# A change to a kernel

A Trainium2 kernel in raw Bass for eight cores. Each change is traced through the code before it is run; then its result is given, and at the end why.

## The inputs

From the reference program:

~~~python
kernel_name = 'mk_macaron_d1_jaxref_1024_bb3f45'
def setup_inputs(seed: int = 0):
    np.random.seed(seed)
    _w = jnp.asarray
    def _L0_attn_setup():
        import jax, jax.numpy as jnp
        import numpy as np
        B, S, E, H = (4, 4096, 1024, 16)
        D = E // H
        def _xavier(key, out_f, in_f):
            lim = float(np.sqrt(6.0 / (in_f + out_f)))
            return jax.random.uniform(key, (out_f, in_f), jnp.float32, -lim, lim)
        def _feature_map(t):
            return jax.nn.elu(t) + 1.0
        key = jax.random.key(seed)
        ks = jax.random.split(key, 9)
        x = jax.random.normal(ks[0], (B, S, E), jnp.float32)
        Wq = _xavier(ks[1], E, E)
        Wk = _xavier(ks[2], E, E)
        Wv = _xavier(ks[3], E, E)
        Wo = _xavier(ks[4], E, E)
        bq = jnp.zeros((E,), jnp.float32)
        bk = jnp.zeros((E,), jnp.float32)
        bv = jnp.zeros((E,), jnp.float32)
        bo = jnp.zeros((E,), jnp.float32)
        return {'x': x, 'Wq': Wq, 'bq': bq, 'Wk': Wk, 'bk': bk, 'Wv': Wv, 'bv': bv, 'Wo': Wo, 'bo': bo}
    _L0_attn_in = _L0_attn_setup()
    def _L0_ffn_setup():
        import jax, jax.numpy as jnp
        import numpy as np
        DIM = 1024
        MOE_HID = 512
        SHARED_HID = 2048
        N_EXPERTS = 16
        TOP_K = 2
        NORM_TOPK_PROB = True
        key = jax.random.key(seed)
        ks = jax.random.split(key, 9)
        s = 0.02
        x = jax.random.normal(ks[0], (2, 1024, DIM), dtype=jnp.float32)
        Wg = jax.random.normal(ks[1], (N_EXPERTS, DIM), dtype=jnp.float32) * s
        We_gate = jax.random.normal(ks[2], (N_EXPERTS, MOE_HID, DIM), dtype=jnp.float32) * s
        We_up = jax.random.normal(ks[3], (N_EXPERTS, MOE_HID, DIM), dtype=jnp.float32) * s
        We_down = jax.random.normal(ks[4], (N_EXPERTS, DIM, MOE_HID), dtype=jnp.float32) * s
        Ws_gate = jax.random.normal(ks[5], (SHARED_HID, DIM), dtype=jnp.float32) * s
        Ws_up = jax.random.normal(ks[6], (SHARED_HID, DIM), dtype=jnp.float32) * s
        Ws_down = jax.random.normal(ks[7], (DIM, SHARED_HID), dtype=jnp.float32) * s
        Wsg = jax.random.normal(ks[8], (1, DIM), dtype=jnp.float32) * s
        return {'x': x, 'Wg': Wg, 'We_gate': We_gate, 'We_up': We_up, 'We_down': We_down, 'Ws_gate': Ws_gate, 'Ws_up': Ws_up, 'Ws_down': Ws_down, 'Wsg': Wsg}
    _L0_ffn_in = _L0_ffn_setup()
    _d = {
        "L0_attn_x": _L0_attn_in["x"],
        "L0_attn_Wq": _L0_attn_in["Wq"],
        "L0_attn_bq": _L0_attn_in["bq"],
        "L0_attn_Wk": _L0_attn_in["Wk"],
        "L0_attn_bk": _L0_attn_in["bk"],
        "L0_attn_Wv": _L0_attn_in["Wv"],
        "L0_attn_bv": _L0_attn_in["bv"],
        "L0_attn_Wo": _L0_attn_in["Wo"],
        "L0_attn_bo": _L0_attn_in["bo"],
        "L0_ffn_Wg": _L0_ffn_in["Wg"],
        "L0_ffn_We_gate": _L0_ffn_in["We_gate"],
        "L0_ffn_We_up": _L0_ffn_in["We_up"],
        "L0_ffn_We_down": _L0_ffn_in["We_down"],
        "L0_ffn_Ws_gate": _L0_ffn_in["Ws_gate"],
        "L0_ffn_Ws_up": _L0_ffn_in["Ws_up"],
        "L0_ffn_Ws_down": _L0_ffn_in["Ws_down"],
        "L0_ffn_Wsg": _L0_ffn_in["Wsg"],
    }
    _x0 = _d["L0_attn_x"]
    _d["L0_attn_x"] = jax.random.normal(jax.random.fold_in(jax.random.key(seed), 1), (8, 2048, 1024), dtype=_x0.dtype)
    del _x0
    return _d
~~~

## The kernel

This version passes the check below. Parts that the changes do not touch are left out, as marked.

~~~python
import numpy as np
from contextlib import ExitStack
import concourse.bass as bass
import concourse.mybir as mybir
from concourse.bass_utils import run_bass_kernel_spmd
F32 = mybir.dt.float32
BF16 = mybir.dt.bfloat16
I32 = mybir.dt.int32
AF = mybir.ActivationFunctionType
ALU = mybir.AluOpType
AX = mybir.AxisListType
D = 1024
T = 2048
NTT = T // 128
NC = D // 128
NEXP = 16
HID = 512
SHID = 2048
NSTR = 3
NR = 48
PER = NR // NSTR
LN_EPS = 1e-5
Z_EPS = 1e-6
FFN1, FFN2 = 0, 1
NYP = (4, 8)
LN_F1, LN_AT, LN_F2 = 0, 1, 2
LN_GRP = (4, 2, 4)
LN_G0 = (0, 4, 12)
SCRATCH = 4096
class Plan:
    def __init__(self, lead, tail):
        self.units = []
        for m in lead.replace(" ", ""):
            if m == "S":
                i = sum(u[0] == "S" for u in self.units)
                self.units.append(("S", i // 4, i % 4))
            else:
                self.units.append(("R", sum(u[0] == "R" for u in self.units), 0))
        self.units += [("S", g, b) for g, b in tail]
        self.S = {(u[1], u[2]): n for n, u in enumerate(self.units) if u[0] == "S"}
        self.R = {u[1]: n for n, u in enumerate(self.units) if u[0] == "R"}
        self.first = {self.S[7, b]: self.S[6, b] for b in range(4)} if len(tail) == 8 else {}
        self.G0, self.D0, self.A0, self.hslot, self.cons = [], [], [], [], []
        g = d = a = i = 0
        for n, u in enumerate(self.units):
            self.G0.append(g)
            self.D0.append(d)
            self.A0.append(a)
            self.hslot.append(i % 2)
            g += 2 if u[0] == "S" else 1
            i += u[0] == "S"
            if u[0] == "R":
                self.cons += [("y", u[1] * 2 + o + 1) for o in range(2)]
                d += 2
            elif n not in self.first.values():
                self.cons += [("add", a + o + 1) for o in range(8)]
                d += 8
                a += 8
        if len(tail) == 8:
            for n, u in enumerate(self.units):
                if u[0] == "S" and u[1] >= 6:
                    self.hslot[n] = {(6, 0): 0, (6, 1): 1, (7, 0): 2, (7, 1): 3,
                                     (6, 2): 0, (7, 2): 2, (6, 3): 1, (7, 3): 3}[u[1], u[2]]
        self.n_g, self.n_d = g, d
        self.rows = {}
        for k in range(NR):
            self.rows.setdefault(self.R[max(k - 1, 0)] - 1, []).append(k)
P = [Plan("SSSS SSSS SS RRSRRSRRR SRSRRSRRSRRR SRSRRSRRSRRR SRRSRRRSRRRSRRRR SRRSRRRSRRRSRRRRR",
          [(7, 0), (7, 1), (7, 2), (7, 3)]),
     Plan("SSSS SSSS SS RRS RRRS RRRS RRRS RRRS RRRS RRRS RRRS RRRS RRRS RRRS RRRS RRRRS RRRRS RRRRR",
          [(6, 0), (6, 1), (7, 0), (7, 1), (6, 2), (7, 2), (6, 3), (7, 3)])]
NU = len(P[0].units)
N_G = P[0].n_g
N_D = P[0].n_d
COMBINE = [
    {(P[0].S[7, 2], 4): [0], (P[0].S[7, 3], 2): [1], (P[0].S[7, 3], 4): [2]},
    {(P[1].S[7, 0], 4): [0], (P[1].S[7, 1], 2): [1], (P[1].S[7, 1], 4): [2, 3], (P[1].S[6, 2], 2): [4],
     (P[1].S[6, 2], 4): [5, 6], (P[1].S[7, 2], 4): [7, 8], (P[1].S[6, 3], 2): [9], (P[1].S[6, 3], 4): [10, 11],
     (P[1].S[7, 3], 4): [12, 13]},
]
AUX = {
    FFN1: {(P[0].S[0, b], 0): [("lg", b)] for b in range(4)},
    FFN2: {(P[1].S[0, 0], 0): [("ln", 10)], (P[1].S[0, 0], 1): [("ln", 11)], (P[1].S[0, 0], 2): [("lg", 2)],
           **{(P[1].S[0, 1], j): [("ln", 12 + j)] for j in range(4)},
           (P[1].S[0, 2], 0): [("lg", 3)]},
}
for _b in range(3):
    for _j in range(4):
        AUX[FFN1].setdefault((P[0].S[0, _b], _j), []).append(("ln", 4 * _b + 4 + _j))
for _f in (FFN1, FFN2):
    AUX[_f][P[_f].S[1, 0], 3] = [("rank", 0)]
    AUX[_f][P[_f].S[1, 3], 1] = [("idx", 0)]
LG_UNIT = {FFN1: {P[0].S[0, b]: b for b in range(4)}, FFN2: {P[1].S[0, 0]: 2, P[1].S[0, 2]: 3}}
def build():
    nc = bass.Bass("TRN2", target_bir_lowering=False, dynamic_dma_scratch_size=SCRATCH)
    x_in = nc.dram_tensor("x_in", [T, D], F32, kind="ExternalInput")
    Wa = nc.dram_tensor("Wa", [4, 128, NC * D], F32, kind="ExternalInput")
    bq_c = nc.dram_tensor("bq_c", [128, NC], F32, kind="ExternalInput")
    b_r = nc.dram_tensor("b_r", [3, D], F32, kind="ExternalInput")
    wg_c = nc.dram_tensor("wg_c", [128, NC * 17], F32, kind="ExternalInput")
    We = [nc.dram_tensor(f"We{c}", [NEXP * 128, 4096], F32, kind="ExternalInput") for c in range(3)]
    Ws = nc.dram_tensor("Ws", [8 * 128, 6144], F32, kind="ExternalInput")
    out = nc.dram_tensor("out", [T, D], F32, kind="ExternalOutput")
    xnd = nc.dram_tensor("xnd", [T, D], BF16)
    ypair = nc.dram_tensor("ypair", [2 * T, D], F32)
    with ExitStack() as ctx:
        top = [(nc.sbuf_base + 31) // 32 * 32]
        def sb(name, shape, dtype, at=None):
            n = int(np.prod(shape[1:])) * (2 if dtype == BF16 else 4)
            off = top[0] if at is None else at
            if at is None:
                top[0] = off + (n + 31) // 32 * 32
            return nc.alloc_sbuf_tensor_at(name, shape, dtype, offset=off)
        def sem(name):
            return ctx.enter_context(nc.semaphore(name))
        x_sb = sb("x_sb", [128, NTT, D], F32)
        xnT = sb("xnT", [128, NC, T], BF16)
        o_w3 = top[0]
        wst = [sb(f"wst{s}", [128, 3, 4096], BF16) for s in range(NSTR)]
        o_sl = top[0]
        slab = sb("slab", [128, 3, 2048], BF16)
        o_hts = top[0]
        hTs = sb("hTs", [128, 2, 2, 512], BF16)
        o_sg = top[0]
        sg = sb("sg", [128, 2, 512], BF16)
        o_y = top[0]
        y = [sb(f"y{j}", [128, D], F32) for j in range(3)]
        o_xg = top[0]
        xg = [sb(f"xg{j}", [128, D], BF16) for j in range(3)]
        xgT = sb("xgT", [128, 3, NC, 128], BF16)
        o_h = top[0]
        h_r = sb("h_r", [128, 512], BF16)
        hT_r = sb("hT_r", [128, 4, 128], BF16)
        ident = sb("ident", [128, 128], BF16)
        upper = sb("upper", [128, 128], BF16)
        ones = sb("ones", [128, 128], BF16)
        wg = sb("wg", [128, NC, 17], BF16)
        tri = sb("tri", [128, 16, 16], BF16)
        c16 = sb("c16", [128, 16], F32)
        io48 = sb("io48", [128, 48], F32)
        io128 = sb("io128", [128, 128], BF16)
        tp1 = sb("tp1", [128, 16], F32)
        pcol = sb("pcol", [128, 1], F32)
        eps = sb("eps", [128, 1], F32)
        neg1 = sb("neg1", [128, 1], F32)
        bqs = sb("bqs", [128, NC], F32)
        wts = sb("wts", [128, 3, NTT], F32)
        thz = sb("thz", [128, NTT], F32)
        thd = sb("thd", [128, NTT], F32)
        dm = sb("dm", [128, NTT], F32)
        gat = sb("gat", [128, NR], I32)
        sca = sb("sca", [128, NR], I32)
        wli = sb("wli", [128, NR], I32)
        bst = sb("bst", [128, 4, 12], F32)
        mv = sb("mv", [128, NTT, 2], F32)
        sd = sb("sd", [128, NTT], F32)
        rs = sb("rs", [128, NTT], F32)
        nb = sb("nb", [128, NTT], F32)
        den = sb("den", [128, 2, 16], F32)
        KVb = sb("KVb", [128, 8, 130], BF16)
        L17 = sb("L17", [128, NTT, 17], F32)
        o_w2 = o_w3 + 2 * 24576
        slab1 = sb("slab1", [128, 3, 2048], BF16, o_w2)
        hTx = sb("hTx", [128, 2, 2, 512], BF16, o_xg + 8192)
        xn = [sb(f"xn{j}", [128, D], BF16, o_y + 2048 * j) for j in range(4)]
        yp = [sb(f"yp{j}", [128, 2, D], F32, at) for j, at in enumerate(
            (o_xg, o_w2 + 16384, o_w3, o_w3 + 8192, o_w3 + 16384, o_w3 + 24576,
             o_w3 + 32768, o_w3 + 40960))]
        wo = sb("wo", [128, NC, D], BF16, o_w3)
        wq = sb("wq", [128, NC, D], BF16, o_w3 + 16384)
        wv = sb("wv", [128, NC, D], BF16, o_w3 + 32768)
        wk = sb("wk", [128, NC, D], BF16, o_w3 + 49152)
        bk2 = sb("bk2", [2, D], BF16, o_y + 8192)
        bvr = sb("bvr", [1, D], BF16, o_y + 10240)
        Vp = [sb(f"Vp{j}", [128, 16, 65], BF16, o_sl + 4096 + 2080 * j) for j in range(2)]
        Ks = sb("Ks", [128, 2, D], BF16, o_hts)
        ek = sb("ek", [128, 2, 512], BF16, o_sg)
        eq = sb("eq", [128, 2, 512], BF16, o_hts)
        rq = sb("rq", [128, 2, 512], BF16, o_hts + 2048)
        Ob = sb("Ob", [128, 16, 64], BF16, o_sg)
        QT = [sb("QT0", [128, NC, 512], BF16, o_xg), sb("QT1", [128, NC, 512], BF16, o_w2 + 16384)]
        OT = sb("OT", [128, 2, NC, 128], BF16, o_w2 + 12288)
        bor = sb("bor", [1, D], BF16, o_h)
        Aoh = sb("Aoh", [128, 32, 128], BF16, o_y)
        Bf = sb("Bf", [128, 32, 3, 48], BF16, o_y + 8192)
        gt1 = sb("gt1", [128, 16, 16], F32, o_y + 17408)
        gt2 = sb("gt2", [128, 16, 16], F32, o_y + 18432)
        cmp = sb("cmp", [128, 48, 16], BF16, o_y + 17408)
        oh1 = sb("oh1", [128, 16, 16], F32, o_y + 19456)
        oh2 = sb("oh2", [128, 16, 16], F32, o_y + 20480)
        M = sb("M", [128, 16, 16], BF16, o_y + 21504)
        ixs = sb("ixs", [128, 3, 48], F32, o_y + 22016)
        gv = sb("gv", [128, 4, 16], F32, o_y + 22592)
        gs = sb("gs", [128, 3, 32], F32, o_y + 22848)
        gj = sb("gj", [128, 3, 48], F32, o_y + 23232)
        pb = [ctx.enter_context(nc.psum_tensor(f"pb{i}", [128, 512], F32)) for i in range(8)]
        pT6 = pb[6][:, :].bitcast(BF16)
        pT7 = pb[7][:, :].bitcast(BF16)
        s_x = [sem(f"x_loaded{t}") for t in range(NTT)]
        s_c = sem("bq_loaded")
        s_wg = sem("wg_loaded")
        s_xnd = [sem(f"xn_stored{j}") for j in range(4)]
        s_w = [[sem(f"w{s}{c}_loaded") for c in range(3)] for s in range(NSTR)]
        s_sl = [sem(f"slab_loaded{c}") for c in range(3)]
        s_sl1 = [sem(f"slab1_loaded{c}") for c in range(3)]
        s_ga = [sem(f"rows_gathered{j}") for j in range(4)]
        s_sc = [sem(f"y_scattered{j}") for j in range(3)]
        s_yp = [sem(f"ypair_loaded{j}") for j in range(8)]
        s_wa = [sem(f"attn_w_loaded{j}") for j in range(4)]
        s_bk = [sem("k_bias_loaded"), sem("v_bias_loaded")]
        s_bo = sem("o_bias_loaded")
        s_out = [sem(f"out_stored{j}") for j in range(2)]
        p_set = sem("pool_consts")
        p_at = sem("attn_rows_set")
        p_xg = sem("rows_zeroed")
        e_ln = sem("xn_transposed")
        e_lg = sem("logits_done")
        e_rk = sem("ranks_done")
        e_ix = sem("slots_inverted")
        e_x = sem("rows_transposed")
        e_g = sem("gate_mm")
        e_u = sem("up_mm")
        e_h = sem("h_transposed")
        e_d = sem("down_mm")
        e_k = sem("k_mm")
        e_v = sem("v_mm")
        e_kv = sem("kv_mm")
        e_q = sem("q_mm")
        e_nm = sem("num_mm")
        e_ot = sem("o_transposed")
        e_wo = sem("wo_mm")
        a_sq = sem("std_done")
        a_xn = sem("xn_done")
        a_ln = sem("xnT_copied")
        a_tz = sem("tanh_z")
        a_td = sem("tanh_d")
        a_sg = sem("silu_done")
        a_xt = sem("xgT_copied")
        a_y = sem("y_copied")
        a_ek = sem("k_exp")
        a_v = sem("v_copied")
        a_eq = sem("q_exp")
        a_rq = sem("q_relu")
        a_ot = sem("oT_copied")
        d_st = sem("ln_stats")
        d_mv = sem("ln_moments")
        d_rc = sem("ln_recip")
        d_rs = sem("ln_scales")
        d_lc = sem("logits_copied")
        d_sig = sem("sig_done")
        d_g = sem("gate_steps")
        d_h = sem("h_done")
        d_ht = sem("hT_copied")
        d_ad = sem("x_plus_shared")
        d_c0 = sem("x_plus_first")
        d_cb = sem("x_plus_second")
        d_k = sem("k_features")
        d_kb = sem("kv_block_steps")
        d_q = sem("q_features")
        d_den = sem("den_steps")
        d_o = sem("o_scaled")
        d_at = sem("x_plus_attn")
        block = ctx.enter_context(nc.Block())
        NGATE = 50
        G_M, G_TH, G_WL, G_W, G_AB, G_IX = 12, 13, 25, 36, 43, 50
        CONSTS = 14
        def xcol(kc, t0, n):
            return xnT[:, kc, t0:t0 + n]
        def lg_ap(bank, b):
            return pb[bank][:, b * 68:(b + 1) * 68]
        def lg_bank(f, b):
            return 6 if f == FFN2 and b < 2 else 7
        def sw(f, k):
            return 16 * (f * PER + k // NSTR + 1)
        def sl_count(f, g):
            return 16 * (f * 7 + (1 if g == 0 else g))
        def yp_count(f, t):
            return t // 4 + 1 if f == FFN1 else (4 if t % 8 < 4 else 0) + t // 8 + 1
        def slot(j):
            return j % 4
        def slab_of(f, g):
            return slab1 if g == 1 or (f == FFN2 and g == 7) else slab
        def hid(f, n, hc):
            j = P[f].hslot[n]
            return hTs[:, j, hc, :] if j < 2 else hTx[:, j - 2, hc, :]
        @block.tensor
        def _(e):
            def ln_tile(l, t):
                i = l * NTT + t
                e.wait_ge(a_xn, i + 1)
                e.wait_ge(a_ln, i)
                for kc in range(NC):
                    m = e.transpose(pT6[:, kc * 128:(kc + 1) * 128], xn[slot(t)][:, kc * 128:(kc + 1) * 128],
                                    ident[:, :])
                m.then_inc(e_ln, 1)
            def logits(f, b):
                l = LN_F1 if f == FFN1 else LN_F2
                e.wait_ge(a_ln, l * NTT + 4 * b + 4)
                e.wait_ge(d_lc, f * 4 + b)
                bank = lg_bank(f, b)
                for t in range(4 * b, 4 * b + 4):
                    for kc in range(NC):
                        m = e.matmul(pb[bank][:, t * 17:(t + 1) * 17], xcol(kc, t * 128, 128), wg[:, kc, :],
                                     start=(kc == 0), stop=(kc == NC - 1))
                m.then_inc(e_lg, 1)
            def rank(f):
                e.wait_ge(d_g, f * NGATE + G_M)
                e.wait_ge(d_lc, f * 4 + 4)
                e.matmul(pb[7][:, 0:256], upper[:, :], M[:, :, :].rearrange("p t e -> p (t e)"),
                         start=True, stop=False, skip_group_check=True)
                for t in range(NTT):
                    m = e.matmul(pb[7][:, (t + 1) * 16:272], ones[:, :],
                                 bass.AP(M, t * 16, [[256, 128], [0, NTT - t], [1, 16]]),
                                 start=False, stop=(t == NTT - 1), skip_group_check=True)
                m.then_inc(e_rk, 1)
            def invert(f):
                e.wait_ge(d_g, f * NGATE + G_AB)
                for kt in range(32):
                    n = 96 if kt < 16 else 144
                    m = e.matmul(pb[7][:, 0:n], Aoh[:, kt, :],
                                 Bf[:, kt, :, :].rearrange("p a j -> p (a j)")[:, 0:n],
                                 start=(kt == 0), stop=(kt == 31), skip_group_check=True)
                m.then_inc(e_ix, 1)
            def aux(f, n, j):
                for kind, a in AUX[f].get((n, j), []):
                    if kind == "ln":
                        ln_tile(LN_F1 if f == FFN1 else LN_F2, a)
                    elif kind == "lg":
                        logits(f, a)
                    elif kind == "rank":
                        rank(f)
                    else:
                        invert(f)
            def rows_T(f, n):
                for k in P[f].rows.get(n, []):
                    if k == 0:
                        e.wait_ge(a_ln, (NTT if f == FFN1 else 3 * NTT))
                    e.wait_ge(a_xt, f * NR + k)
                    e.wait_ge(s_ga[k % 3], 16 * (f * 16 + k // 3 + 1))
                    for kc in range(NC):
                        m = e.transpose(pT6[:, kc * 128:(kc + 1) * 128], xg[k % 3][:, kc * 128:(kc + 1) * 128],
                                        ident[:, :])
                    m.then_inc(e_x, 1)
# ... lines 344 to 354 left out
            def down_s(f, n, o0, o1):
                if n < 0 or P[f].units[n][0] != "S" or n in P[f].first.values():
                    return
                parts = [P[f].first[n], n] if n in P[f].first else [n]
                e.wait_ge(d_h, f * N_G + P[f].G0[n] + 2)
                for p in parts:
# ... lines 361 to 373 left out
            def down_r(f, n):
# ... lines 375 to 379 left out
                for o in range(2):
                    q = P[f].D0[n] + o
                    drained(f, q)
                    for kc in range(4):
                        m = e.matmul(pb[2 + q % 4][:, :], hT_r[:, kc, :],
                                     wst[a % NSTR][:, 2, kc * 1024 + o * 512: kc * 1024 + o * 512 + 512],
                                     start=(kc == 0), stop=(kc == 3))
                    m.then_inc(e_d, 1)
            def slab_in(f, g, c):
                if g == 1:
                    e.wait_ge(s_sl1[c], 16 * (f + 1))
                elif f == FFN2 and g == 7:
                    e.wait_ge(s_sl1[c], 48)
                else:
                    e.wait_ge(s_sl[c], sl_count(f, g))
            def drained(f, q):
                if q >= 4:
                    who, cnt = P[f].cons[q - 4]
                    if who == "add":
                        e.wait_ge(d_ad, f * 256 + cnt)
                    else:
                        e.wait_ge(a_y, f * 2 * NR + cnt)
            def ffn(f):
                l = LN_F1 if f == FFN1 else LN_F2
                for n, (kind, a, b) in enumerate(P[f].units):
                    i = f * N_G + P[f].G0[n]
                    if kind == "S":
                        w = slab_of(f, a)
                        if a == 0:
                            e.wait_ge(a_ln, l * NTT + 4 * b + 4)
                        for hc in range(2):
                            if b == 0 and hc == 0:
                                slab_in(f, a, 0)
                            e.wait_ge(a_sg, i + hc)
                            for kc in range(NC):
                                m = e.matmul(pb[0][:, :], w[:, 0, kc * 256 + hc * 128: kc * 256 + hc * 128 + 128],
                                             xcol(kc, b * 512, 512), start=(kc == 0), stop=(kc == NC - 1))
                            m.then_inc(e_g, 1)
                            if hc == 0:
                                h_T(f, n)
                            aux(f, n, 2 * hc)
                            down_s(f, n - 1, 4 * hc, 4 * hc + 2)
                            if b == 0 and hc == 0:
                                slab_in(f, a, 1)
                            e.wait_ge(d_h, i + hc)
                            for kc in range(NC):
                                m = e.matmul(pb[1][:, :], w[:, 1, kc * 256 + hc * 128: kc * 256 + hc * 128 + 128],
                                             xcol(kc, b * 512, 512), start=(kc == 0), stop=(kc == NC - 1))
                            m.then_inc(e_u, 1)
                            aux(f, n, 2 * hc + 1)
                            if hc == 0:
                                down_r(f, n - 1)
                            down_s(f, n - 1, 4 * hc + 2, 4 * hc + 4)
                        rows_T(f, n)
                    else:
                        e.wait_ge(a_xt, f * NR + a + 1)
                        e.wait_ge(s_w[a % NSTR][0], sw(f, a))
                        e.wait_ge(a_sg, i)
                        for kc in range(NC):
                            m = e.matmul(pb[0][:, :], xgT[:, a % 3, kc, :],
                                         wst[a % NSTR][:, 0, kc * 512:(kc + 1) * 512],
                                         start=(kc == 0), stop=(kc == NC - 1))
                        m.then_inc(e_g, 1)
                        h_T(f, n)
                        down_s(f, n - 1, 0, 4)
                        e.wait_ge(s_w[a % NSTR][1], sw(f, a))
                        e.wait_ge(d_h, i)
                        for kc in range(NC):
                            m = e.matmul(pb[1][:, :], xgT[:, a % 3, kc, :],
                                         wst[a % NSTR][:, 1, kc * 512:(kc + 1) * 512],
                                         start=(kc == 0), stop=(kc == NC - 1))
                        m.then_inc(e_u, 1)
                        rows_T(f, n)
                        down_r(f, n - 1)
                        down_s(f, n - 1, 4, 8)
# ... lines 455 to 463 left out
            def kv(t):
                e.wait_ge(d_k, 2 * t + 2)
                e.wait_ge(a_v, 2 * t + 2)
                for pr in range(8):
                    bank = (4, 5, 7)[pr // 3]
                    c0 = (pr % 3) * 130
                    m = e.matmul(pb[bank][:, c0:c0 + 130], Ks[:, t % 2, pr * 128:(pr + 1) * 128],
                                 Vp[t % 2][:, 2 * pr:2 * pr + 2, :].rearrange("p a b -> p (a b)"),
                                 start=(t == 0 and pr % 3 == 0), stop=(t == NTT - 1), skip_group_check=True)
                m.then_inc(e_kv, 1)
# ... lines 474 to 529 left out
            def out_T(t):
                e.wait_ge(d_o, 3 * t + 3)
                if t:
                    e.wait_ge(a_ot, t)
                of = Ob[:, :, :].rearrange("p h c -> p (h c)")
                for kc in range(NC):
                    m = e.transpose(pT6[:, kc * 128:(kc + 1) * 128], of[:, kc * 128:(kc + 1) * 128], ident[:, :])
                m.then_inc(e_ot, 1)
# ... lines 538 to 553 left out
            for t in range(NTT):
# ... lines 555 to 565 left out
                if t in (10, 14):
                    logits(FFN2, (t - 10) // 4)
                    e.wait_ge(d_lc, 5 + (t - 10) // 4)
                out_T(t)
# ... lines 570 to 572 left out
            e.wait_ge(a_rq, 32)
            ffn(FFN2)
            down_s(FFN2, NU - 1, 0, 8)
        @block.scalar
        def _(e):
            def std(l, b):
                s = slice(LN_GRP[l] * b, LN_GRP[l] * b + LN_GRP[l])
                e.wait_ge(d_mv, l * NTT + s.stop)
                e.activation(sd[:, s], mv[:, s, 1], AF.Sqrt,
                             bias=eps[:, :]).then_inc(a_sq, 1)
# ... lines 583 to 593 left out
            def ln_copy(l, t):
                i = l * NTT + t
                e.wait_ge(e_ln, i + 1)
                e.activation(xnT[:, :, t * 128:(t + 1) * 128], pT6.rearrange("p (c t) -> p c t", t=128),
                             AF.Copy).then_inc(a_ln, 1)
            def tanh_z(f, b):
                e.wait_ge(d_lc, f * 4 + b + 1)
                e.activation(thz[:, 4 * b:4 * b + 4], L17[:, 4 * b:4 * b + 4, 16], AF.Tanh,
                             scale=0.5).then_inc(a_tz, 1)
            def tanh_d(f):
                e.wait_ge(d_g, f * NGATE + G_TH)
                e.activation(thd[:, :], dm[:, :], AF.Tanh, scale=0.5).then_inc(a_td, 1)
            def aux(f, n, j):
                for kind, a in AUX[f].get((n, j), []):
                    if kind == "ln":
                        ln_copy(LN_F1 if f == FFN1 else LN_F2, a)
            def silu(i):
                e.wait_ge(e_g, i + 1)
                if i >= 2:
                    e.wait_ge(d_h, i - 1)
                e.activation(sg[:, i % 2, :], pb[0][:, :], AF.Silu).then_inc(a_sg, 1)
# ... lines 615 to 624 left out
            def ffn(f):
                for n, (kind, a, b) in enumerate(P[f].units):
                    i = f * N_G + P[f].G0[n]
                    silu(i)
                    aux(f, n, 0)
                    if kind == "S":
                        aux(f, n, 1)
                        y_copy(f, n - 1)
                        silu(i + 1)
                        aux(f, n, 2)
                        aux(f, n, 3)
                        if n in LG_UNIT[f]:
                            tanh_z(f, LG_UNIT[f][n])
                        if a == 1 and b == 0:
                            tanh_d(f)
                    if f == FFN1 and kind == "S" and a == 0 and b < 2:
                        std(LN_F1, b + 2)
                        for t in range(4 * b + 8, 4 * b + 12):
                            norm(LN_F1, t)
                    if f == FFN2 and kind == "S" and a == 0 and b == 0:
                        for t in range(12, 16):
                            norm(LN_F2, t)
                    for k in P[f].rows.get(n, []):
                        e.wait_ge(e_x, f * NR + k + 1)
                        e.activation(xgT[:, k % 3, :, :].rearrange("p c t -> p (c t)"), pT6,
                                     AF.Copy).then_inc(a_xt, 1)
                    if f == FFN1 and kind == "S" and a == 7 and b == 3:
                        std(LN_AT, 0)
                        norm(LN_AT, 0)
                        norm(LN_AT, 1)
                    if kind == "R":
                        y_copy(f, n - 1)
# ... lines 657 to 671 left out
            for t in range(NTT):
                for n in range(2):
                    j = 2 * t + n
                    e.wait_ge(e_k, j + 1)
                    if j >= 2:
                        e.wait_ge(d_k, j - 1)
                    else:
                        e.wait_ge(d_h, N_G)
                    e.activation(ek[:, n, :], pb[n][:, :], AF.Exp, bias=neg1[:, :]).then_inc(a_ek, 1)
# ... lines 681 to 692 left out
            def q_act(i):
                if i >= 2:
                    e.wait_ge(d_q, i - 1)
                else:
                    e.wait_ge(e_kv, NTT)
                qc = i % NC
# ... lines 699 to 704 left out
            for t in range(NTT):
# ... lines 706 to 714 left out
                if t in (10, 14):
                    tanh_z(FFN2, (t - 10) // 4)
                if t % 4 == 0 and t:
                    std(LN_F2, t // 4 - 1)
# ... lines 719 to 721 left out
            std(LN_F2, 3)
            ffn(FFN2)
            y_copy(FFN2, NU - 1)
        @block.vector
        def _(e):
# ... lines 727 to 752 left out
            def logits_copy(f, b):
                e.wait_ge(e_lg, f * 4 + b + 1)
                if f:
                    e.wait_ge(d_g, NGATE)
                    e.wait_ge(a_tz, 4)
                e.tensor_copy(L17[:, 4 * b:4 * b + 4, :].rearrange("p t e -> p (t e)"),
                              lg_ap(lg_bank(f, b), b)).then_inc(d_lc, 1)
            def sig(f, b):
                e.wait_ge(a_tz, f * 4 + b + 1)
                if f:
                    e.wait_ge(d_ad, 256)
                e.tensor_scalar(wts[:, 2, 4 * b:4 * b + 4], thz[:, 4 * b:4 * b + 4], 0.25, 0.25,
                                op0=ALU.mult, op1=ALU.add).then_inc(d_sig, 1)
# ... lines 766 to 768 left out
            def over_e(j):
                return bass.AP(gv, j * 16, [[64, 128], [1, 16], [0, 16]])
# ... lines 771 to 807 left out
            BIG = 12582912.0
            def weight_rows(f):
# ... lines 810 to 814 left out
                e.wait_ge(d_g, g + 14)
                e.tensor_scalar(cnt, cnt, BIG, None, op0=ALU.add).then_inc(d_g, 1)
                e.wait_ge(d_g, g + 15)
                e.tensor_scalar(cnt, cnt, BIG, 1.0, op0=ALU.subtract, op1=ALU.max).then_inc(d_g, 1)
# ... lines 819 to 853 left out
            def split_slots(f):
# ... lines 855 to 857 left out
                e.wait_ge(d_g, g + 31)
                e.tensor_scalar(tl, tl, BIG, None, op0=ALU.add).then_inc(d_g, 1)
                e.wait_ge(d_g, g + 32)
                e.tensor_scalar(tl, tl, BIG, None, op0=ALU.subtract).then_inc(d_g, 1)
                e.wait_ge(d_g, g + 33)
                e.scalar_tensor_tensor(rr, tl, -128.0, sl, op0=ALU.mult, op1=ALU.add).then_inc(d_g, 1)
# ... lines 864 to 868 left out
            def tile_hot(f):
                g = f * NGATE
                e.wait_ge(d_g, g + 33)
                for j in range(4):
                    e.wait_ge(s_xnd[j], 64 * (f + 1))
                e.tensor_tensor(Bf[:, :, 2, :], bass.AP(io48, 0, [[48, 128], [0, 32], [1, 48]]),
                                bass.AP(gs, 32, [[96, 128], [1, 32], [0, 48]]), op=ALU.is_equal).then_inc(d_g, 1)
            def tile_fields(f):
                g = f * NGATE
                e.wait_ge(d_g, g + 37)
                for k in range(2):
                    op = e.tensor_tensor(Bf[:, 16 * k:16 * k + 16, 0, :], Bf[:, 16 * k:16 * k + 16, 2, :],
                                         bass.AP(tp1, 0, [[16, 128], [1, 16], [0, 48]]), op=ALU.mult)
                op.then_inc(d_g, 1)
                e.tensor_scalar(Bf[:, :, 1, :], Bf[:, :, 2, :], pcol[:, :], None, op0=ALU.mult).then_inc(d_g, 1)
            def row_hot(f, q):
                g = f * NGATE
                e.wait_ge(d_g, g + 34)
                for j in range(4):
                    e.wait_ge(s_xnd[j], 64 * (f + 1))
                e.tensor_tensor(Aoh[:, 8 * q:8 * q + 8, :], bass.AP(io128, 0, [[128, 128], [0, 8], [1, 128]]),
                                bass.AP(gs, 64 + 8 * q, [[96, 128], [1, 8], [0, 128]]), op=ALU.is_equal
                                ).then_inc(d_g, 1)
# ... lines 892 to 937 left out
            def tail_point(f, n, p):
                for t in COMBINE[f].get((n, p), []):
                    combine(f, t)
                    if f == FFN1:
                        stats(LN_AT, t)
                    if f == FFN1 and t == 1:
                        scales(LN_AT, 0)
            def add_shared(f, n, o0, o1):
# ... lines 946 to 948 left out
                if o0 == 0:
                    if a:
                        e.wait_ge(d_ad, added[f][b])
                        if mixed[f]:
                            e.wait_ge(d_cb, mixed[f])
                    else:
                        e.wait_ge(d_sig, f * 4 + b + 1)
                        if f:
                            e.wait_ge(d_at, 8 * b + 8)
                            e.wait_ge(a_xn, 2 * NTT + 4 * b + 4)
                        else:
                            e.wait_ge(a_xn, 4 * b + 4)
                for o in range(o0, o1):
# ... lines 962 to 979 left out
            def hT_copy(f, n):
                if n >= 0 and P[f].units[n][0] == "R":
                    k = P[f].units[n][1]
                    e.wait_ge(e_h, f * NR + k + 1)
                    e.tensor_copy(hT_r[:, :, :].rearrange("p c t -> p (c t)"), pT7[:, 0:512]).then_inc(d_ht, 1)
            def hidden(f, n, hc):
                i = f * N_G + P[f].G0[n]
                e.wait_ge(a_sg, i + hc + 1)
                e.wait_ge(e_u, i + hc + 1)
                dst = hid(f, n, hc) if P[f].units[n][0] == "S" else h_r[:, :]
                e.tensor_tensor(dst, sg[:, (i + hc) % 2, :], pb[1][:, :], op=ALU.mult).then_inc(d_h, 1)
            def ffn(f):
                for n, (kind, a, b) in enumerate(P[f].units):
                    hT_copy(f, n - 1)
                    gate_point(f, n, 0)
                    if kind == "R":
                        add_shared(f, n - 1, 0, 4)
                        hidden(f, n, 0)
                        add_shared(f, n - 1, 4, 8)
                        continue
                    add_shared(f, n - 1, 0, 2)
                    if n in LG_UNIT[f] and not (f == FFN2 and LG_UNIT[f][n] == 2):
                        logits_copy(f, LG_UNIT[f][n])
                    hidden(f, n, 0)
                    gate_point(f, n, 1)
                    add_shared(f, n - 1, 2, 4)
                    gate_point(f, n, 2)
                    tail_point(f, n, 2)
                    add_shared(f, n - 1, 4, 6)
                    if n in LG_UNIT[f] and f == FFN2 and LG_UNIT[f][n] == 2:
                        logits_copy(f, LG_UNIT[f][n])
                    hidden(f, n, 1)
                    gate_point(f, n, 3)
                    add_shared(f, n - 1, 6, 8)
                    if n in LG_UNIT[f]:
                        sig(f, LG_UNIT[f][n])
                    if f == FFN1 and a == 0 and b < 2:
                        for t in range(4 * b + 8, 4 * b + 12):
                            stats(LN_F1, t)
                        scales(LN_F1, b + 2)
                    gate_point(f, n, 4)
                    tail_point(f, n, 4)
                if f == FFN2:
                    combine(f, 14)
                    combine(f, 15)
                add_shared(f, NU - 1, 0, 8)
# ... lines 1026 to 1030 left out
            for t in range(NTT):
                for n in range(2):
                    j = 2 * t + n
                    e.wait_ge(a_ek, j + 1)
                    if t >= 2:
                        e.wait_ge(e_kv, t - 1)
                    else:
                        e.wait_ge(e_d, N_D)
                    e.scalar_tensor_tensor(Ks[:, t % 2, n * 512:(n + 1) * 512], ek[:, n, :], 1.0, pb[n][:, :],
# ... lines 1040 to 1053 left out
            def q_feat(i):
                blk, qc = divmod(i, NC)
                e.wait_ge(a_rq, i + 1)
                if blk >= 2:
                    e.wait_ge(e_nm, 4 * (blk - 1))
                if blk < 2 and qc == 0:
                    e.wait_ge(d_cb, NTT)
                e.scalar_tensor_tensor(QT[blk % 2][:, qc, :], eq[:, i % 2, :], 1.0, rq[:, i % 2, :],
                                       op0=ALU.min, op1=ALU.add).then_inc(d_q, 1)
            for i in range(NC):
                q_feat(i)
            for t in range(NTT):
                e.wait_ge(e_nm, t + 1)
                dn = den[:, t % 2, :]
                for j, n in enumerate((6, 6, 4)):
                    src = pb[2 + j][:, 0:n * 65].rearrange("p (a c) -> p a c", c=65)
                    e.tensor_scalar(den[:, t % 2, 6 * j:6 * j + n], src[:, :, 64], Z_EPS, None, op0=ALU.add
                                    ).then_inc(d_den, 1)
                e.wait_ge(d_den, 4 * t + 3)
                e.reciprocal(dn, dn).then_inc(d_den, 1)
                e.wait_ge(d_den, 4 * t + 4)
                if t:
                    e.wait_ge(e_ot, t)
                for j, n in enumerate((6, 6, 4)):
                    src = pb[2 + j][:, 0:n * 65].rearrange("p (a c) -> p a c", c=65)
                    e.tensor_tensor(Ob[:, 6 * j:6 * j + n, :], src[:, :, 0:64],
                                    bass.AP(den, (t % 2) * 16 + 6 * j, [[32, 128], [1, n], [0, 64]]), op=ALU.mult
                                    ).then_inc(d_o, 1)
                if t < 12:
                    q_feat(8 + 2 * t)
                    q_feat(9 + 2 * t)
                if t:
                    for n in range(2):
                        xs = x_sb[:, t - 1, n * 512:(n + 1) * 512]
                        e.wait_ge(e_wo, 2 * (t - 1) + n + 1)
                        e.tensor_tensor(xs, xs, pb[(5, 7)[n]][:, :], op=ALU.add).then_inc(d_at, 1)
                    stats(LN_F2, t - 1)
                if t % 4 == 0 and t:
                    scales(LN_F2, t // 4 - 1)
                if t in (10, 14):
                    logits_copy(FFN2, (t - 10) // 4)
                    sig(FFN2, (t - 10) // 4)
            for n in range(2):
                xs = x_sb[:, NTT - 1, n * 512:(n + 1) * 512]
                e.wait_ge(e_wo, 2 * (NTT - 1) + n + 1)
                e.tensor_tensor(xs, xs, pb[(5, 7)[n]][:, :], op=ALU.add).then_inc(d_at, 1)
            stats(LN_F2, NTT - 1)
            scales(LN_F2, 3)
            ffn(FFN2)
        @block.gpsimd
        def _(e):
            r_w = e.to_reg(NEXP * 128 - 1)
            r_x = e.to_reg(T - 1)
            r_y = e.to_reg(2 * T - 1)
            def shared(dst, sems, g, c):
                e.dma_start(dst[:, c, :], Ws[g * 128:(g + 1) * 128, c * 2048:(c + 1) * 2048]).then_inc(sems[c], 16)
            e.dma_start(wg[:, :, :].rearrange("p c g -> p (c g)"), wg_c[:, :]).then_inc(s_wg, 16)
            shared(slab, s_sl, 0, 0)
            shared(slab, s_sl, 0, 1)
            e.memset(ident[:, :], 0.0).then_inc(p_set, 1)
            e.memset(upper[:, :], 1.0).then_inc(p_set, 1)
            e.memset(ones[:, :], 1.0).then_inc(p_set, 1)
            e.memset(tri[:, :, :], 1.0).then_inc(p_set, 1)
            e.memset(eps[:, :], LN_EPS).then_inc(p_set, 1)
            e.memset(neg1[:, :], -1.0).then_inc(p_set, 1)
            e.wait_ge(p_set, 4)
            e.affine_select(out=ident[:, :], in_=ident[:, :], compare_op=ALU.not_equal, fill=1.0, base=0,
                            pattern=[[-1, 128]], channel_multiplier=1).then_inc(p_set, 1)
            e.affine_select(out=upper[:, :], in_=upper[:, :], compare_op=ALU.is_gt, fill=0.0, base=0,
                            pattern=[[1, 128]], channel_multiplier=-1).then_inc(p_set, 1)
            e.affine_select(out=tri[:, :, :], in_=tri[:, :, :], compare_op=ALU.is_ge, fill=0.0, base=0,
                            pattern=[[1, 16], [-1, 16]], channel_multiplier=0).then_inc(p_set, 1)
            e.iota(c16[:, :], [[-1, 16]], base=16, channel_multiplier=0,
                   allow_small_or_imprecise_dtypes=True).then_inc(p_set, 1)
            e.iota(io48[:, :], [[1, 48]], base=0, channel_multiplier=0,
                   allow_small_or_imprecise_dtypes=True).then_inc(p_set, 1)
            e.iota(io128[:, :], [[1, 128]], base=0, channel_multiplier=0,
                   allow_small_or_imprecise_dtypes=True).then_inc(p_set, 1)
            e.iota(tp1[:, :], [[1, 16]], base=1, channel_multiplier=0,
                   allow_small_or_imprecise_dtypes=True).then_inc(p_set, 1)
            e.iota(pcol[:, :], [[0, 1]], base=0, channel_multiplier=1,
                   allow_small_or_imprecise_dtypes=True).then_inc(p_set, 1)
            e.wait_ge(s_x[7], 16)
            shared(slab, s_sl, 0, 2)
            e.wait_ge(s_x[13], 16)
            for c in range(3):
                shared(slab1, s_sl1, 1, c)
            e.wait_ge(s_sl1[0], 16)
            for c in range(3):
                e.dma_start(wst[0][:, c, :], We[c][0:128, :]).then_inc(s_w[0][c], 16)
            def weights(f, k, c):
                s, i = k % NSTR, k // NSTR
                j = s * PER + i
                e.indirect_dma_start(
                    out=wst[s][:, c, :], out_offset=None, in_=We[c][:, :],
                    in_offset=bass.IndirectOffsetOnAxis(ap=wli[:, j:j + 1], axis=0),
                    bounds_check=r_w, oob_is_err=False).then_inc(s_w[s][c], 16)
            def gather(f, k):
                j = (k % NSTR) * PER + k // NSTR
                if k >= 3:
                    e.wait_ge(e_x, f * NR + k - 2)
                e.indirect_dma_start(
                    out=xg[k % 3][:, :], out_offset=None, in_=xnd[:, :],
                    in_offset=bass.IndirectOffsetOnAxis(ap=gat[:, j:j + 1], axis=0),
                    bounds_check=r_x, oob_is_err=False).then_inc(s_ga[k % 3], 16)
            def scatter(f, k):
                j = (k % NSTR) * PER + k // NSTR
                e.wait_ge(a_y, f * 2 * NR + 2 * k + 2)
                e.indirect_dma_start(
                    out=ypair[:, :], out_offset=bass.IndirectOffsetOnAxis(ap=sca[:, j:j + 1], axis=0),
                    in_=y[k % 3][:, :], in_offset=None,
                    bounds_check=r_y, oob_is_err=False).then_inc(s_sc[k % 3], 16)
            def paced(f, k, c):
                m = 3 * k + c - 6
                if m >= 0:
                    e.wait_ge(s_w[(m // 3) % NSTR][m % 3], sw(f, m // 3))
            def next_shared(f, n, c):
                if n < 0 or P[f].units[n][0] != "S" or P[f].units[n][2] != 3 or P[f].units[n][1] in ((1, 7), (1, 6, 7))[f]:
                    return
                g = P[f].units[n][1]
                if c == 2:
                    e.wait_ge(e_d, f * N_D + P[f].D0[n] + 8)
                else:
                    e.wait_ge((e_g, e_u)[c], f * N_G + P[f].G0[n] + 2)
                shared(slab, s_sl, 2 if g == 0 else g + 1, c)
            def ffn(f):
                for n, (kind, a, b) in enumerate(P[f].units):
                    i = f * N_G + P[f].G0[n]
                    if n > 1 and P[f].units[n - 2][0] == "R":
                        scatter(f, P[f].units[n - 2][1])
                    next_shared(f, n, 0)
                    next_shared(f, n, 1)
                    next_shared(f, n - 1, 2)
                    if kind == "S" and a == 1 and b == 1:
                        e.wait_ge(d_g, f * NGATE + G_WL)
                        for c in range(3):
                            weights(f, 1, c)
                    if kind == "S" and a == 1 and b == 3:
                        e.wait_ge(d_g, f * NGATE + G_IX)
                        for j in range(3):
                            e.memset(xg[j][:, :], 0.0).then_inc(p_xg, 1)
                        e.wait_ge(p_xg, 3 * (f + 1))
                        for k in range(3):
                            gather(f, k)
                    if kind == "S" and a == 2 and b == 0:
                        e.wait_ge(e_d, f * N_D + P[f].D0[P[f].S[1, 3]] + 8)
                        for c in range(3):
                            paced(f, 2, c)
                            weights(f, 2, c)
                    if kind == "R":
                        if a == 0:
                            gather(f, 3)
                        if a + 4 < NR:
                            gather(f, a + 4)
                        if a + NSTR < NR:
                            e.wait_ge(e_g, i + 1)
                            paced(f, a + NSTR, 0)
                            weights(f, a + NSTR, 0)
                            e.wait_ge(e_u, i + 1)
                            paced(f, a + NSTR, 1)
                            weights(f, a + NSTR, 1)
                    if n and P[f].units[n - 1][0] == "R":
                        k = P[f].units[n - 1][1]
                        e.wait_ge(e_d, f * N_D + P[f].D0[n - 1] + 2)
                        if k + NSTR < NR:
                            paced(f, k + NSTR, 2)
                            weights(f, k + NSTR, 2)
                        if f == FFN2 and k == NR - 1:
                            for c in range(3):
                                shared(slab1, s_sl1, 7, c)
            def attn_w(dst, j):
                e.dma_start(dst[:, :, :].rearrange("p c o -> p (c o)"), Wa[j, :, :]).then_inc(s_wa[j], 16)
            def bias_rows():
                e.wait_ge(s_sc[2], 256)
                e.memset(bk2[:, :], 1.0).then_inc(p_at, 1)
                e.wait_ge(p_at, 1)
                e.dma_start(bk2[0:1, :], b_r[0:1, :]).then_inc(s_bk[0], 16)
                e.dma_start(bvr[:, :], b_r[1:2, :]).then_inc(s_bk[1], 16)
            def v_ones():
                e.wait_ge(e_d, N_D)
                for j in range(2):
                    e.memset(Vp[j][:, :, 64:65], 1.0).then_inc(p_at, 1)
                e.dma_start(bor[:, :], b_r[2:3, :]).then_inc(s_bo, 16)
            ffn(FFN1)
            bias_rows()
            e.wait_ge(s_yp[3], 32 * yp_count(FFN1, 3))
            attn_w(wk, 0)
            attn_w(wv, 1)
            v_ones()
            attn_w(wq, 2)
            e.wait_ge(d_cb, NTT)
            attn_w(wo, 3)
            e.wait_ge(e_kv, NTT)
            for c in range(3):
                shared(slab, s_sl, 0, c)
            for c in range(3):
                shared(slab1, s_sl1, 1, c)
            e.wait_ge(e_wo, 2 * NTT)
            for c in range(3):
                e.dma_start(wst[0][:, c, :], We[c][0:128, :]).then_inc(s_w[0][c], 16)
            ffn(FFN2)
            for j in range(3):
                e.wait_ge(s_sc[j], 16 * 32)
        @block.sync
        def _(e):
            e.dma_start(bqs[:, :], bq_c[:, :]).then_inc(s_c, 16)
            def store_xn(l, t):
                e.wait_ge(a_xn, l * NTT + t + 1)
                e.dma_start(xnd[t * 128:(t + 1) * 128, :], xn[slot(t)][:, :]).then_inc(s_xnd[slot(t)], 16)
            def load_pair(f, t):
                if t == 0:
                    for j in range(3):
                        e.wait_ge(s_sc[j], 256 * (f + 1))
                if f == FFN1 and t == 4:
                    e.wait_ge(s_wa[1], 16)
                if t >= NYP[f]:
                    e.wait_ge(d_cb, f * NTT + t - NYP[f] + 1)
                for k in range(2):
                    e.dma_start(yp[t % NYP[f]][:, k, :], ypair[k * T + t * 128:k * T + (t + 1) * 128, :]
                                ).then_inc(s_yp[t % NYP[f]], 16)
            for t in range(NTT):
                store_xn(LN_F1, t)
            for t in range(NTT):
                load_pair(FFN1, t)
            for t in range(NTT):
                store_xn(LN_F2, t)
            def store_out(b):
                for t in range(4 * b, 4 * b + 4):
                    e.wait_ge(d_cb, NTT + t + 1)
                    e.wait_ge(d_ad, 256 + P[FFN2].A0[P[FFN2].S[7, b]] + 2 * (t % 4) + 2)
                    e.dma_start(out[t * 128:(t + 1) * 128, :], x_sb[:, t, :]).then_inc(s_out[t % 2], 16)
            for t in range(12):
                load_pair(FFN2, t)
            store_out(0)
            for t in range(12, 16):
                load_pair(FFN2, t)
            for b in range(1, 4):
                store_out(b)
            for j in range(2):
                e.wait_ge(s_out[j], 16 * 8)
    return nc
def _stage(inputs):
    f = np.float32
    def arr(k):
        return np.asarray(inputs[k], dtype=f)
    def rows(w):
        o, d = w.shape
        return w.T.reshape(d // 128, 128, o).transpose(1, 0, 2).reshape(128, -1)
    c = np.ascontiguousarray
    Wa = c(np.stack([rows(arr(f"L0_attn_W{n}")) for n in ("k", "v", "q", "o")], 0))
    bq = c(arr("L0_attn_bq").reshape(NC, 128).T)
    b_r = c(np.stack([arr("L0_attn_bk"), arr("L0_attn_bv"), arr("L0_attn_bo")], 0))
    wg = c(rows(np.concatenate([arr("L0_ffn_Wg"), arr("L0_ffn_Wsg")], 0)))
    We = []
    for k in ("gate", "up", "down"):
        w = arr(f"L0_ffn_We_{k}")
        We.append(c(np.concatenate([rows(w[i]) for i in range(NEXP)], 0)))
    sgt, sup, sdn = arr("L0_ffn_Ws_gate"), arr("L0_ffn_Ws_up"), arr("L0_ffn_Ws_down")
    Ws = c(np.concatenate([np.concatenate([rows(sgt[g * 256:(g + 1) * 256]), rows(sup[g * 256:(g + 1) * 256]),
                                           rows(sdn[:, g * 256:(g + 1) * 256])], 1) for g in range(8)], 0))
    shared = {"Wa": Wa, "bq_c": bq, "b_r": b_r, "wg_c": wg, "We0": We[0], "We1": We[1], "We2": We[2], "Ws": Ws}
    x = arr("L0_attn_x")
    in_maps = []
    for core in range(8):
        m = dict(shared)
        m["x_in"] = c(x[core])
        in_maps.append(m)
    return in_maps
def kernel(**inputs):
    in_maps = _stage(inputs)
    nc = build()
    res = run_bass_kernel_spmd(nc, in_maps, core_ids=list(range(8)))
    out = np.stack([np.asarray(r["out"]) for r in res.results], axis=0)
    return np.ascontiguousarray(out.astype(np.float32))
~~~

## The check

Each version is built for the chip and then run in the instruction-level simulator with its race detector on. The run must end, and the outputs must be finite and agree with the reference within bounds. A version can fail by a data race, a semaphore race, a deadlock, NaN or inf, wrong values, a read of memory that it has not written, or a refusal by the build. The simulator fills memory that was never written with NaN and refuses most reads of bytes that still belong to an earlier tile. The race detector takes semaphore waits and drains, with what follows from them, as order. Queue order serves between TensorE's matmuls and transposes, except in the row-tile case below; on another engine it does not order a compute instruction's write after an earlier compute instruction's read, whatever the distance. It also counts as data races, when nothing orders them, two engines on one PSUM bank and 32-partition quadrant, reads included; two matmuls from different row tiles of one tiling mode into one bank and quadrant; and two Pool instructions in which different Q7 cores both read or both write the same 16 partitions, the cores being counted from each operand's start partition. A wait on an engine's compute instruction covers its earlier compute instructions. Most reads of SBUF or PSUM bytes last written under another tensor's name are refused, padding included.

## Change 1, to the kernel above

~~~diff
--- before.py
+++ after.py
@@ -103,6 +103,7 @@
     out = nc.dram_tensor("out", [T, D], F32, kind="ExternalOutput")
     xnd = nc.dram_tensor("xnd", [T, D], BF16)
     ypair = nc.dram_tensor("ypair", [2 * T, D], F32)
+    Wd = nc.dram_tensor("Wd", [NEXP * 128, 4096], BF16)
     with ExitStack() as ctx:
         top = [(nc.sbuf_base + 31) // 32 * 32]
         def sb(name, shape, dtype, at=None):
@@ -209,6 +210,7 @@
         s_wa = [sem(f"attn_w_loaded{j}") for j in range(4)]
         s_bk = [sem("k_bias_loaded"), sem("v_bias_loaded")]
         s_bo = sem("o_bias_loaded")
+        s_wd = sem("down_w_copied")
         s_out = [sem(f"out_stored{j}") for j in range(2)]
         p_set = sem("pool_consts")
         p_at = sem("attn_rows_set")
@@ -1144,8 +1146,10 @@
             def weights(f, k, c):
                 s, i = k % NSTR, k // NSTR
                 j = s * PER + i
+                if f == FFN2 and k == 1 and c == 2:
+                    e.wait_ge(s_wd, 16 * NEXP)
                 e.indirect_dma_start(
-                    out=wst[s][:, c, :], out_offset=None, in_=We[c][:, :],
+                    out=wst[s][:, c, :], out_offset=None, in_=(Wd if f == FFN2 and c == 2 else We[c])[:, :],
                     in_offset=bass.IndirectOffsetOnAxis(ap=wli[:, j:j + 1], axis=0),
                     bounds_check=r_w, oob_is_err=False).then_inc(s_w[s][c], 16)
             def gather(f, k):
@@ -1234,6 +1238,10 @@
                 for j in range(2):
                     e.memset(Vp[j][:, :, 64:65], 1.0).then_inc(p_at, 1)
                 e.dma_start(bor[:, :], b_r[2:3, :]).then_inc(s_bo, 16)
+            def copy_down(i):
+                if i >= 2:
+                    e.wait_ge(s_wd, 16 * (i - 1))
+                e.dma_start(Wd[i * 128:(i + 1) * 128, :], We[2][i * 128:(i + 1) * 128, :]).then_inc(s_wd, 16)
             ffn(FFN1)
             bias_rows()
             e.wait_ge(s_yp[3], 32 * yp_count(FFN1, 3))
@@ -1243,11 +1251,15 @@
             attn_w(wq, 2)
             e.wait_ge(d_cb, NTT)
             attn_w(wo, 3)
+            for i in range(3):
+                copy_down(i)
             e.wait_ge(e_kv, NTT)
             for c in range(3):
                 shared(slab, s_sl, 0, c)
             for c in range(3):
                 shared(slab1, s_sl1, 1, c)
+            for i in range(3, NEXP):
+                copy_down(i)
             e.wait_ge(e_wo, 2 * NTT)
             for c in range(3):
                 e.dma_start(wst[0][:, c, :], We[c][0:128, :]).then_inc(s_w[0][c], 16)
~~~

### Trace

1. The hunks in order.
   - A DRAM tensor `Wd` is added, `[NEXP * 128, 4096]` = 2048 x 4096 BF16, with no external kind.
   - One semaphore `s_wd` is added.
   - `weights` waits `s_wd >= 16 * NEXP` = 256 when `f == FFN2 and k == 1 and c == 2`, and for FFN2 with c = 2 it reads `Wd` in place of `We[2]`.
   - `copy_down(i)` on gpsimd waits `16 * (i - 1)` on `s_wd` from i = 2, then copies 128 rows of `We[2]` into `Wd`, adding 16.
   - Copies 0 to 2 are issued after `attn_w(wo, 3)`.
   - Copies 3 to 15 are issued after the `slab1` loads and before `e.wait_ge(e_wo, 2 * NTT)`.

2. Space. `Wd` is 2048 x 4096 x 2 bytes = 16 MiB of DRAM, against 24 GiB per NeuronCore pair. No SBUF tensor is added, so the `top` offsets do not move. The printed semaphore list with `s_wd` stays near 115, against the 256 on the core, of which some are reserved. Space raises no fault.

3. Legality of the new copy. Source rows are F32 and destination rows BF16, so the DMA casts. The Trainium skill's DMA page ties a cast during DMA to SWDGE, issued from GpSimd, and `copy_down` stands in the gpsimd block. Both sides are 128 x 4096 slices of rows `i*128:(i+1)*128`, so shapes agree. A row is 16 KiB in the source, and the existing load `wst[0][:, c, :]` from `We[c][0:128, :]` has the same source shape and cast. The gather from `Wd` is BF16 into BF16 `wst[s][:, 2, :]`, with a 4096-element row on each side. The operands are legal.

4. Are the values the same? Before, the gather cast F32 rows of `We[2]` to BF16 on the way to `wst`. Now the cast happens on the way to `Wd`, and the gather moves BF16 unchanged: one rounding in both cases. `Wd` has the same row count and order as `We[2]`, so index `wli` and bound `r_w` = 2047 still fit. Row e*128+p of `We[2]` lands at row e*128+p of `Wd`. Values agree.

5. Is every byte of `Wd` written before its first read? i runs over 0, 1, 2 and then 3 to 15, so 16 copies cover rows 0 to 2047. Reads start in `ffn(FFN2)`. The load of k = 0 there comes from the explicit loop `We[c][0:128, :]`, not from `weights`. The first `weights` call is at `a == 1 and b == 1` with k = 1, c = 0, 1, 2; c = 2 waits for 256. Total increments are 16 x 16 = 256, so that wait needs all copies. Later reads, k = 2 onward, are issued behind that wait on the same sequencer. There is no read before a write and no data race on `Wd`. FFN1 still reads `We[2]`.

6. Deadlock? For i = 2 the wait is 16, with 32 already issued; for i = 3 it is 32 with 48 issued; for i = 15 it is 224 with 240 issued. Each threshold lies below what has been issued. The copies themselves depend on no engine. They delay `e.wait_ge(e_wo, 2 * NTT)` and the `wst[0]` loads, but no attention step is printed as waiting on those loads. The first slab loads for FFN2, into `slab` and `slab1`, come before copies 3 to 15. No cycle appears in the printed lines.

7. Neighbours in memory. `copy_down` only reads `We[2]`, an input that nothing writes, and only writes `Wd`. The SBUF overlays `wo`, `wq`, `slab1` and `wst` are untouched by it. Nothing there races.

8. What can satisfy each wait on `s_wd`? Trace the increments.
   - i = 0: no wait; copy 0 in flight, up to 16.
   - i = 1: no wait; copy 1 in flight beside copy 0, up to 32 in all.
   - i = 2: wait 16 while copies 0 and 1 are both unwaited. The count 16 can come from copy 0 alone, from copy 1 alone, or from some increments of each.
   - i = 3: wait 32 with copies 0, 1, 2 issued. Any 32 of 48 increments meet it.
   - i = 8: wait 112 with copies 0 to 7 issued, 128 in all. The missing 16 may belong to either late copy.
   - i = 15: wait 224 with 240 issued, the same shape.

   Does issue from one queue order the increments? The Trainium skill's DMA page says a DMA runs on up to 16 engines that finish independently. It warns that with two DMAs in flight on one semaphore, a wait for the earlier one's count can pass before it has landed, and it asks for one semaphore per in-flight slot. Nothing between copy 0 and copy 1 waits for completion. In the second batch `e.wait_ge(e_kv, NTT)` concerns TensorE and says nothing about these copies. So from i = 2 each wait can be met by different increments.

9. Is that form already accepted somewhere in the kernel? `paced` also waits for an older load, but on `s_w[(m // 3) % NSTR][m % 3]`, nine separate semaphores, each with one load in flight. `sw(f, k)` is a full total for that semaphore. `s_yp` gets two increments of 16 and is awaited at `32 * yp_count`, the sum of both, with the reload held by `d_cb`. The final `s_sc` and `s_out` waits are full totals. `p_set` has a wait of 4 with six memsets issued, but those are Pool instructions rather than DMAs. No printed wait takes a partial total of DMAs in flight together on one semaphore, so the new waits differ in kind.

10. Does the pacing protect any data, so that it could matter as a data race? No. Each copy has its own rows, and the only consumer waits for all 256. The ambiguity leaves the data intact; it remains a wait that different increments can meet.

11. Ranking. The value path, coverage, capacity and progress close. What remains is `e.wait_ge(s_wd, 16 * (i - 1))` at i = 2, with copies 0 and 1 both able to supply the 16. It follows from issue order alone, on any schedule, and it is met before FFN2 starts. The forecast is a semaphore race on `s_wd`.

Verdict before the run: it fails with a semaphore race (chance of passing: 8 in 100).

### Result

The version failed with a semaphore race.

~~~text
SemaphoreRace: Pool (I-17495) waits for semaphore $159 down_w_copied >= 16, which can be met by Pool (I-17493) (incremented it to 16) and also by Pool (I-17494) (incremented it to 32): on hardware the wait may pass after either.
~~~

## Trying a fix

Step 8 found this fault at i = 2: I-17495 is the wait for 16 on down_w_copied, and I-17493 and I-17494 are copies 0 and 1. Each of the two in-flight copies needs its own semaphore, with full totals awaited.

~~~diff
--- before.py
+++ after.py
@@ -211,5 +211,5 @@
         s_bk = [sem("k_bias_loaded"), sem("v_bias_loaded")]
         s_bo = sem("o_bias_loaded")
-        s_wd = sem("down_w_copied")
+        s_wd = [sem(f"down_w_copied{j}") for j in range(2)]
         s_out = [sem(f"out_stored{j}") for j in range(2)]
         p_set = sem("pool_consts")
@@ -1148,5 +1148,6 @@
                 j = s * PER + i
                 if f == FFN2 and k == 1 and c == 2:
-                    e.wait_ge(s_wd, 16 * NEXP)
+                    for s2 in range(2):
+                        e.wait_ge(s_wd[s2], 16 * (NEXP // 2))
                 e.indirect_dma_start(
                     out=wst[s][:, c, :], out_offset=None, in_=(Wd if f == FFN2 and c == 2 else We[c])[:, :],
@@ -1241,6 +1242,6 @@
             def copy_down(i):
                 if i >= 2:
-                    e.wait_ge(s_wd, 16 * (i - 1))
-                e.dma_start(Wd[i * 128:(i + 1) * 128, :], We[2][i * 128:(i + 1) * 128, :]).then_inc(s_wd, 16)
+                    e.wait_ge(s_wd[i % 2], 16 * (i // 2))
+                e.dma_start(Wd[i * 128:(i + 1) * 128, :], We[2][i * 128:(i + 1) * 128, :]).then_inc(s_wd[i % 2], 16)
             ffn(FFN1)
             bias_rows()
~~~

Copy i waits for 16 * (i // 2) on s_wd[i % 2], the full total of that semaphore's earlier copies, so only one set of increments can meet it. Each semaphore ends at 128, and weights waits for both before the first read of Wd. The cost is one more semaphore. The remaining risk is a second fault in the copies or the gather that the first message hid; the trace shows none, so a pass is likely. Chance of passing: 92 in 100.

The patched version passed the check.

The run confirms that full totals on two semaphores remove the race and that no second fault was hidden behind it in the check; it was not run on a chip. The patch cures the fault. It keeps all 16 copies and the BF16 gathers for FFN2, still allows two copies in flight, and gives up only one more semaphore. The printed code shows no other place with this slip; some lines are left out. The hunks ran together, so none is proven alone.

## Why change 1 failed

The deciding rule comes from the message and from the Trainium skill's DMA page: a DMA's engines finish independently, so two DMAs in flight on one semaphore can fill a partial count between them. Among DMA increments on one semaphore, one left uncounted is safe only when it is ordered after the wait or after the counted ones, and copy 1's is ordered after neither.

Before the change nothing here needed a wait: `weights` read `We[2]`, an input that no instruction writes.

On a chip the early pass would spoil only the pacing: more copies could be in flight than intended. Each copy has its own rows of `Wd`, and the failing version's reader waits for all 256, so the data would be right. Whether looser pacing could overfill the Pool descriptor carveout is not settled by the code.

The trace in hindsight. The forecast was right, and step 8 decided it.

Recounted: `16 * NEXP` = 256; thresholds 16, 32, 112 and 224 at i = 2, 3, 8 and 15, against 32, 48, 128 and 240 already issued; `Wd` is 16 MiB. These hold.

Step 9's contrast with `paced` and `s_yp` holds on the printed lines. Step 6 looked only at printed lines for a cycle, and some attention lines are left out. The patched version, with the same copies in the same places, ran to its end and passed, which supports the closures on legality, coverage, values and progress.

To carry over. When a change paces DMAs through one semaphore, compare each wait's threshold with all the increments that can land on that semaphore before the wait passes. Where the threshold leaves one uncounted, it is a race unless that increment is ordered after the wait or after the increments that the wait counted.
